# A change to a kernel

A Trainium2 kernel in Tile. Each change is traced through the code before it is run; then its result is given, and at the end why.

## The inputs

From the reference program:

~~~python
kernel_name = 'mk_decoder_preln_d2_seqx_r4_3a4373'
~~~

The reference program's inputs, by name, type and shape:

~~~text
x: float32 [16, 112, 256]
ctx_1024: float32 [16, 375, 256]
L0_attn_Wq: float32 [256, 256]
L0_attn_bq: float32 [256]
L0_attn_Wk: float32 [256, 256]
L0_attn_bk: float32 [256]
L0_attn_Wv: float32 [256, 256]
L0_attn_bv: float32 [256]
L0_attn_Wo: float32 [256, 256]
L0_attn_bo: float32 [256]
L0_xattn_W_Q: float32 [256, 256]
L0_xattn_b_Q: float32 [256]
L0_xattn_W_K: float32 [256, 256]
L0_xattn_b_K: float32 [256]
L0_xattn_W_V: float32 [256, 256]
L0_xattn_b_V: float32 [256]
L0_xattn_W_O: float32 [256, 256]
L0_xattn_b_O: float32 [256]
L0_ffn_gate_w: float32 [256, 16]
L0_ffn_gate_b: float32 [16]
L0_ffn_shared_wg: float32 [256, 128]
L0_ffn_shared_wu: float32 [256, 128]
L0_ffn_shared_wd: float32 [128, 256]
L0_ffn_experts_wg: float32 [16, 256, 128]
L0_ffn_experts_wu: float32 [16, 256, 128]
L0_ffn_experts_wd: float32 [16, 128, 256]
L1_attn_W_qkv: float32 [256, 3072]
L1_attn_W_out: float32 [1024, 256]
L1_xattn_g1: float32 [256]
L1_xattn_b1: float32 [256]
L1_xattn_g2: float32 [256]
L1_xattn_b2: float32 [256]
L1_xattn_Wq: float32 [256, 512]
L1_xattn_Wkv: float32 [256, 1024]
L1_xattn_Wout: float32 [512, 256]
L1_xattn_bout: float32 [256]
L1_ffn_router_w: float32 [256, 8]
L1_ffn_router_b: float32 [8]
L1_ffn_w_c_fc: float32 [8, 256, 1024]
L1_ffn_b_c_fc: float32 [8, 1, 1024]
L1_ffn_w_gate: float32 [8, 256, 1024]
L1_ffn_b_gate: float32 [8, 1, 1024]
L1_ffn_w_c_proj: float32 [8, 1024, 256]
L1_ffn_b_c_proj: float32 [8, 1, 256]
~~~

## The kernel

This version passes the check below. Parts that the changes do not touch are left out, as marked.

~~~python
from contextlib import ExitStack
import numpy as np
import concourse.bass as bass
import concourse.tile as tile
from concourse import mybir
from concourse._compat import with_exitstack
F32 = mybir.dt.float32
U32 = mybir.dt.uint32
AF = mybir.ActivationFunctionType
ALU = mybir.AluOpType
AX = mybir.AxisListType
PSUM = bass.MemoryType.PSUM
DRAM = bass.MemoryType.DRAM
B, L, D = 16, 112, 256
S = 375
KC = 125
NKC = S // KC
NT = B * L
E0 = 16
BLK = 128
NB0 = (2 * NT + E0 * (BLK - 1)) // BLK
NB_MEAN = 2 * NT // BLK + E0 // 2
E1, CAP, HF = 8, 33, 1024
HB = B // 2
P0 = 12
PB = CAP - P0
NA, NL = P0 * B, PB * B
RANKS = 4
EPS_LN = 1e-5
EPS_Z = 1e-6
BIG = 1e30
def _constants():
    p = np.arange(128)
    idx = (np.float32(np.pi / 2) * np.arange(1, L + 1, dtype=np.float32) / np.float32(L)).astype(np.float32)
    sin, cos = np.sin(idx), np.cos(idx)
    tok = np.zeros((128, 2), np.float32)
    tok[:L, 0], tok[:L, 1] = sin, cos
    both = 14.0 * (tok[:L].astype(np.float64) @ tok[:L].astype(np.float64).T)
    comp = np.zeros((128, L))
    comp[:L] = both
    sums = np.zeros((128, 2))
    sums[:L, 0] = both.sum(axis=0)
    sums[:L, 1] = 1 / tok[:L].astype(np.float64).sum(axis=1)
    half = np.arange(8)
    block = np.concatenate(
        [p[:, None] // 16 == np.arange(128)[None, :] // 16, p[:, None] // 16 == half[None, :]], axis=1
    )
    rows = lambda r: np.broadcast_to(np.asarray(r, np.float32)[None, :], (128, len(r)))
    parts = {
        "ident": np.eye(128),
        "tok": tok,
        "block": block,
        "comp": comp,
        "sums": sums,
        "one16": (p[:, None] % 32 == 16),
        "none_id": 2 * NT + p[:, None],
        "before": p[:, None] < np.arange(L)[None, :],
        "ones": np.ones((128, 128)),
# ... lines 59 to 65 stand in the diff
                & ((p[:, None] + 128 * i) // E0 < np.arange(B * E0)[None, :] // E0)
                for i in range(2)
            ],
            axis=1,
        ),
        "same": p[:, None] % E0 == np.arange(E0)[None, :],
        "full": rows(BLK * np.arange(NT // BLK)),
        "lower": rows((np.arange(E0)[None, :] < np.arange(E0)[:, None]).ravel()),
        "io_blk": rows(np.arange(NB0)),
        "row_id": 2 * p[:, None] + np.concatenate([2 * L * np.arange(B) + k for k in range(2)])[None, :],
    }
    at, out, o = {}, [], 0
    for name, a in parts.items():
        at[name] = (o, a.shape[1])
        out.append(np.asarray(a, np.float32))
        o += a.shape[1]
    return np.ascontiguousarray(np.concatenate(out, axis=1)), at
CONSTS, CONST_AT = _constants()
@with_exitstack
def tile_decoder(ctx: ExitStack, tc: tile.TileContext, t: dict, out: bass.AP):
    nc = tc.nc
    def pool(stack, name, bufs, **kw):
        return stack.enter_context(tc.tile_pool(name=name, bufs=bufs, **kw))
    cp = pool(ctx, "const", 1)
    xp = pool(ctx, "x", 1)
    sm = pool(ctx, "small", 3)
    wp = pool(ctx, "w", 1)
    banks = pool(ctx, "ps", 8, space=PSUM, reuse_waits="tile")
    dr = pool(ctx, "dram", 1, space=DRAM)
    def bank():
        return banks.tile([128, 512], F32, tag="B", name="pT")
    mm = nc.tensor.matmul
    def mm_sum(o, terms):
        for i, (l, r) in enumerate(terms):
            mm(o, l, r, start=(i == 0), stop=(i == len(terms) - 1))
    def bcast(ap, n):
        return ap.unsqueeze(len(ap.shape)).to_broadcast(list(ap.shape) + [n])
    def over(ap, n):
        return ap.unsqueeze(1).to_broadcast([ap.shape[0], n, ap.shape[1]])
    x = xp.tile([L, B, D], F32, tag="x", name="x_res")
    xnT = xp.tile([128, 2, NT], F32, tag="xnT", name="xnT")
    call = cp.tile([128, CONSTS.shape[1]], F32, tag="call", name="call")
    early = CONST_AT["before"][0]
    nc.scalar.dma_start(call[:, :early], t["consts"][:, :early])
# ... lines 110 to 114 left out
    def const(name, p=128):
        o, n = CONST_AT[name]
        return call[:p, o : o + n]
    ident = const("ident")
    ones = const("ones")
# ... lines 120 to 125 left out
    def load_w(at, parts):
        views, o = [], at
        for w in parts:
# ... lines 129 to 131 left out
            views.append(v)
# ... lines 133 to 184 left out
    def normed(dst, src, mv, r):
        nc.vector.tensor_scalar(dst, src, mv, r, ALU.subtract, ALU.mult)
    def rstd_pow(r, var):
        nc.gpsimd.tensor_scalar(r, var, EPS_LN, None, ALU.add)
        nc.gpsimd.tensor_tensor(r, r, power[: r.shape[0], : r.shape[1]], ALU.pow)
    def norm_one(lp, b, keep=None, affine=None, dst=None):
        if keep is None:
# ... lines 192 to 195 left out
        xn = lp.tile([L, D], F32, tag="xn", name="xn", bufs=2) if dst is None else dst
        stats_of(mv, x[:, b, :])
        rstd_pow(r, mv[:, 1:2])
        normed(xn, x[:, b, :], mv[:, 0:1], r)
        if affine is not None:
            mv2 = sm.tile([L, 2], F32, tag="nmv", name="nmv", bufs=4)
            r2 = sm.tile([L, 1], F32, tag="nr", name="nr", bufs=4)
            stats_of(mv2, xn)
            rstd_pow(r2, mv2[:, 1:2])
            normed(xn, xn, mv2[:, 0:1], r2)
        def to_xnT():
            pt = bank()
            for c in range(2):
                nc.tensor.transpose(pt[:, c * L : (c + 1) * L], xn[:, c * 128 : (c + 1) * 128], ident[:L, :L])
            if affine is None:
# ... lines 211 to 225 left out
    def top_two(lp, v, n, rev):
        nb = v.shape[1]
        bn = lambda name: lp.tile([L, nb, n], F32, tag=f"tt_{name}", name=name, bufs=1)
        b1 = lambda name: lp.tile([L, nb], F32, tag=f"tt_{name}", name=name, bufs=1)
        got = []
        cur = v
        for k in range(2):
            m, at, oh = b1(f"m{k}"), b1(f"at{k}"), bn(f"oh{k}")
            eq = bn("eq")
            nc.vector.tensor_reduce(m, cur, AX.X, ALU.max)
            nc.vector.tensor_tensor(eq, cur, bcast(m, n), ALU.is_equal)
            nc.vector.tensor_tensor(eq, eq, over(rev, nb), ALU.mult)
            nc.vector.tensor_reduce(at, eq, AX.X, ALU.max)
            nc.vector.tensor_tensor(oh, eq, bcast(at, n), ALU.is_equal)
            got.append((oh, m))
            if k == 0:
                cur = bn("rest")
                nc.vector.scalar_tensor_tensor(
# ... lines 244 to 247 left out
                    ALU.mult,
                    ALU.add,
# ... lines 250 to 272 left out
    def empty_rows():
        nc.gpsimd.memset(fill, 0.0)
        nc.gpsimd.tensor_copy(fill[:, D : D + 1], const("none_id"))
# ... lines 276 to 278 left out
    def swiglu(sp, pg, pu, n):
        sg = sp.tile([128, n], F32, tag=f"sg{n}", name="sg", bufs=3)
        nc.scalar.activation(sg, pg, AF.Silu)
        nc.vector.tensor_tensor(sg, sg, pu, ALU.mult)
        return sg
    AHEAD = (0, 4, 8, 12)
# ... lines 285 to 294 left out
    def norm_ahead(i):
        for j in range(NKC):
            n = AHEAD[i] * NKC + j
            normed(acxs[i][:, j, :], acxs[i][:, j, :], cmv[:, n, 0:1], cr[:, n : n + 1])
# ... lines 299 to 344 left out
    def take(n):
        for _ in range(n):
            ahead.pop(0)()
# ... lines 348 to 351 left out
    one16 = const("one16")
    kz, qz, va, mx = [], [], [], []
    def x0_buffers(p):
        i = len(kz)
        one = lambda shape, name: p.tile(shape, F32, tag=f"{name}{i}", name=f"{name}{i}")
        kz.append(one([128, NQ, S], "kz"))
        qz.append(one([128, NQ, L], "qz"))
        va.append(one([KC, NKC, 16, 32], "va"))
        mx.append(one([L, NQ, 4, 32], "mx"))
# ... lines 361 to 384 left out
    def prep_q(b):
# ... lines 386 to 393 left out
        for hf in range(2):
            nc.vector.tensor_scalar(
                qn[:, hf, :], pq[:, hf * L : (hf + 1) * L], vec(hf), 0.25, ALU.add, ALU.mult
# ... lines 397 to 406 left out
    def prep_v(b):
        cT = cTs.pop(b)
        for j in range(NKC):
            pv = bank()
            mm_sum(pv[:KC, :D], [(cT[:, c, j * KC : (j + 1) * KC], xwv[:, c, :]) for c in range(2)])
            nc.vector.tensor_tensor(
# ... lines 413 to 415 left out
                ALU.add,
            )
    x0_buffers(e0)
    with ExitStack() as ph:
        lp = pool(ph, "a0", 2)
# ... lines 421 to 427 left out
        tok, block = const("tok", L), const("block")
        heads = lambda a: a.rearrange("p (f h) -> p f h", f=2)
        qks, vas, v2s, qss, qfs, kvs, outs, mvs, xns = ({} for _ in range(9))
# ... lines 431 to 442 left out
        def norm0(b):
            mv, r = mvs.pop(b)
            xns[b] = lp.tile([L, D], F32, tag="xn", name="xn", bufs=3)
            normed(xns[b], x[:, b, :], mv[:, 0:1], r)
            nc.gpsimd.tensor_add(x[:, b, :], x[:, b, :], bo2[:, 0, :])
        def norm0_T(b):
            xn = xns.pop(b)
            pt = bank()
            for c in range(2):
                nc.tensor.transpose(pt[:, c * L : (c + 1) * L], xn[:, c * 128 : (c + 1) * 128], ident[:L, :L])
            nc.scalar.copy(xnT[:, :, b * L : (b + 1) * L], pt[:, : 2 * L].rearrange("p (c l) -> p c l", l=L))
        def project0(b):
# ... lines 455 to 460 left out
            nc.vector.tensor_tensor(qkf, pqk[:L, :], bqkv[:, 0:2, :].rearrange("p i d -> p (i d)"), ALU.add)
# ... lines 462 to 464 left out
            nc.vector.tensor_tensor(va, pv[:L, :D], bqkv[:, 2, :], ALU.add)
            nc.gpsimd.tensor_tensor(qk, qk, bcast(top, 16), ALU.subtract)
            nc.scalar.activation(qkf, qkf, AF.Exp)
            qks[b], vas[b] = qk, va
        def by_place(b):
# ... lines 470 to 475 left out
            nc.vector.tensor_reduce(tot, qk[:, 16:, :], AX.X, ALU.add)
            nc.vector.reciprocal(tot, tot)
            rs = sm.tile([L, 2, 16], F32, tag="a0rs", name="rs", bufs=2)
            nc.vector.tensor_tensor(rs, bcast(tok, 16), over(tot, 2), ALU.mult)
            v2 = lp.tile([L, 2, 2, 136], F32, tag="v2", name="v2")
            nc.scalar.copy(v2[:, :, :, 128:], rs.rearrange("p s (f h) -> p f s h", f=2))
            for s, e in enumerate((nc.vector, nc.gpsimd)):
                e.tensor_tensor(
                    v2[:, :, s, :128].rearrange("p f (h m) -> p f h m", m=16),
                    va.rearrange("p (f h m) -> p f h m", f=2, m=16),
                    bcast(heads(rs[:, s, :]), 16),
                    ALU.mult,
                )
            qss[b], v2s[b] = qs, v2
        def features(b):
            qs, v2, qk = qss.pop(b), v2s.pop(b), qks.pop(b)
# ... lines 492 to 500 left out
            for f in range(2):
# ... lines 502 to 509 left out
                nc.vector.tensor_tensor(
                    kv[:, f, :, :136], pk[:, :272].rearrange("p (s n) -> p s n", s=2), over(block, 2), ALU.mult
                )
            qfs[b] = qf
        def branches(b):
            qf, kv, va = qfs.pop(b), kv2[b % 2], vas.pop(b)
# ... lines 516 to 518 left out
            mm(pc[:L, :D], const("comp", L), va, start=True, stop=True)
            o3 = po[:L, :288].rearrange("p (f n) -> p f n", n=144)
            sums = const("sums", L)
# ... lines 522 to 524 left out
            zt = o3[:, :, 128:136]
            nc.vector.tensor_scalar(sq, o3[:, :, 136:], sums[:, 1:2], None, ALU.mult)
            nc.vector.scalar_tensor_tensor(zs[0], sq, EPS_Z, zt, ALU.mult, ALU.max)
            nc.vector.scalar_tensor_tensor(zs[1], sq, sums[:, 0:1], zt, ALU.mult, ALU.add)
            nc.vector.reciprocal(z, z)
# ... lines 530 to 533 left out
            nc.vector.tensor_tensor(
                a[:, 0, :].rearrange("p (f h m) -> p f h m", f=2, m=16),
                o3[:, :, :128].rearrange("p f (h m) -> p f h m", m=16),
                bcast(heads(sh[:, 0, :]), 16),
                ALU.mult,
            )
            nc.vector.tensor_tensor(
                a[:, 1, :].rearrange("p (h m) -> p h m", m=16),
                pc[:L, :D].rearrange("p (h m) -> p h m", m=16),
                bcast(sh[:, 1, :], 16),
                ALU.mult,
# ... lines 545 to 547 left out
        def out_T0(b):
            a = outs.pop(b)
# ... lines 550 to 594 left out
    with ExitStack() as ph:
        lp = pool(ph, "x0", 2)
# ... lines 597 to 609 left out
        mvs, xns = {}, {}
# ... lines 611 to 616 left out
        def norm(b, dst=None):
            mv, r = mvs.pop(b)
            xn = lp.tile([L, D], F32, tag="xn", name="xn", bufs=2) if dst is None else dst
            normed(xn, x[:, b, :], mv[:, 0:1], r)
            xns[b] = xn
        def norm_T(b):
            xn = xns.pop(b)
            pt = bank()
            for c in range(2):
                nc.tensor.transpose(pt[:, c * L : (c + 1) * L], xn[:, c * 128 : (c + 1) * 128], ident[:L, :L])
# ... lines 627 to 630 left out
        def scores(b, g):
            ps = [bank() for _ in range(4)]
# ... lines 633 to 639 left out
        def shifted(b, g):
# ... lines 641 to 643 left out
            nc.vector.tensor_tensor(qm, pm[:, :L], qz[b % 2][:, g, :], ALU.add)
            return qm
        def weights(b, g, qm):
            pw = [bank() for _ in range(4)]
# ... lines 648 to 658 left out
            for i in range(4):
                nc.scalar.activation(pr[:, i, :], pw[i][:KC, : NKC * L], AF.Exp)
# ... lines 661 to 676 left out
        def divide(b):
            oq = oqs.pop(b)
# ... lines 679 to 683 left out
            nc.vector.reciprocal(rd, p3[:, :, 16])
            o = lp.tile([L, D], F32, tag="o", name="o")
            nc.vector.tensor_tensor(
                o.rearrange("p (h d) -> p h d", d=16), p3[:, :, :16], bcast(rd, 16), ALU.mult
            )
            os_[b] = o
        def out_T(b):
            o = os_.pop(b)
# ... lines 692 to 701 left out
        def logits(b):
            pl = bank()
            mm_sum(pl[:L, :E0], [(xT(c, b), gate_w[:, c, :]) for c in range(2)])
            nc.vector.tensor_tensor(lg[:, b, :], pl[:L, :E0], gate_b, ALU.add)
# ... lines 706 to 715 left out
        with tc.manual_schedule(engines={E.PE, E.DVE, E.Pool, E.SP}):
# ... lines 717 to 737 left out
            for n, (b, g) in enumerate(quads):
# ... lines 739 to 753 left out
                if b:
# ... lines 755 to 760 left out
                    if g == 3:
                        out_proj(b - 1, oT.pop(b - 1))
# ... lines 763 to 781 left out
                if behind is not None:
# ... lines 783 to 801 left out
    with ExitStack() as ph:
        lp = pool(ph, "f0", 2)
# ... lines 804 to 826 left out
        kap.append(pool(ph, "ahead", 2))
        with tc.manual_schedule(engines={mybir.EngineType.PE, mybir.EngineType.DVE}):
            lgf = lg.rearrange("p b n -> p (b n)")
            nc.scalar.activation(lgf, lgf, AF.Exp, scale=-1.0)
            nc.vector.tensor_scalar(lgf, lgf, 1.0, None, ALU.add)
            nc.vector.reciprocal(lgf, lgf)
            (oh0, v0), (oh1, v1) = top_two(l1, lg, E0, const("rev16", L))
            flat = lambda a: a.rearrange("p b n -> p (b n)")
            both = one([L, B * E0], "both")
            nc.vector.tensor_add(both, flat(oh0), flat(oh1))
# ... lines 837 to 847 left out
            later = const("later").rearrange("p (i n) -> p i n", i=2)
            mm_sum(
                pr[:L, : B * E0],
                [(const("before", L), both)] + [(cnt[:, i, :], later[:, i, :]) for i in range(2)],
            )
            pn = bank()
            mm_sum(pn[:L, :E0], [(cnt[:, i, :], const("same")) for i in range(2)])
            tot = one([L, B], "tot")
            meta = one([L, 2, B, 2], "meta")
            nc.vector.tensor_add(tot, v0, v1)
            nc.vector.reciprocal(tot, tot)
            nc.vector.tensor_copy(meta[:, :, :, 0], const("row_id", L).rearrange("p (k b) -> p k b", k=2))
            for k, v in enumerate((v0, v1)):
# ... lines 861 to 865 left out
            nc.vector.tensor_tensor(
                nt, over(const("full", L), E0), bcast(pn[:L, :E0], NT // BLK), ALU.is_lt
            )
            nb, sb, end = one([L, E0], "nb"), one([L, E0], "sb"), one([L, E0], "end")
            nc.vector.tensor_reduce(nb, nt, AX.X, ALU.add)
            lo = one([L, E0, E0], "lo")
            nc.vector.tensor_tensor(
                lo, const("lower", L).rearrange("p (e f) -> p e f", f=E0), over(nb, E0), ALU.mult
            )
            nc.vector.tensor_reduce(sb, lo, AX.X, ALU.add)
            pos = one([L, B, E0], "pos")
            nc.vector.scalar_tensor_tensor(
                pos, over(sb, B), float(BLK), pr[:L, : B * E0].rearrange("p (b n) -> p b n", n=E0), ALU.mult, ALU.add
            )
            slots = []
            for k, o in enumerate((oh0, oh1)):
                at, su = one([L, B], f"at{k}"), l1.tile([L, B], U32, tag=f"su{k}", name=f"su{k}")
                nc.vector.tensor_tensor(o, o, pos, ALU.mult)
                nc.vector.tensor_reduce(at, o, AX.X, ALU.add)
                nc.vector.tensor_copy(su, at)
                slots.append(su)
            nc.vector.tensor_add(end, sb, nb)
            eb = l1.tile([1, NB0, E0], F32, tag="eb", name="eb")
            nc.vector.tensor_tensor(
                eb, over(end[:1], NB0), bcast(const("io_blk", 1), E0), ALU.is_le
            )
            ebs = l1.tile([1, NB0], F32, tag="ebs", name="ebs")
            nc.vector.tensor_reduce(ebs, eb, AX.X, ALU.add)
            nc.vector.tensor_scalar(ebs, ebs, float(E0 - 1), 768.0, ALU.min, ALU.mult)
# ... lines 895 to 898 left out
            def scatter(group, dst, at, src):
# ... lines 900 to 905 left out
                tc.declare_no_dep(i, group=group, reason="rows of their own")
                tc.add_to_no_dep_group(group, i)
                names[group].append(i.name)
            def after_all(group, i):
                for n in names[group]:
                    tc.add_manual_dep(
                        i.ins, n, mybir.DependencyInfo(mybir.DependencyClass.Sync, mybir.DependencyReason.DATA), reason="rows"
                    )
            def rows_to(k, g):
                for b in range(4 * g, 4 * g + 4):
                    scatter("xg", xg, slots[k][:, b : b + 1], xrow[:, b, :])
# ... lines 917 to 925 left out
        with tc.manual_schedule(engines={mybir.EngineType.PE, mybir.EngineType.DVE}):
            xbs, xTs, cols, acts, aTs = {}, {}, {}, {}, {}
            def fetch(j):
                if j < stop:
# ... lines 930 to 933 left out
                    if j in (12, 17, 22):
                        with tc.issue_after(got.ins):
                            w_qkv.extend(load_w(2 * WR + 2048 * i, [t["L1_attn_W_qkv"][i]]))
# ... lines 937 to 942 left out
            def up(j):
                cols[j] = nc.tensor.value_load(ebi[0:1, j : j + 1], min_val=0, max_val=(E0 - 1) * 768)
                xt = xTs.pop(j)
# ... lines 946 to 951 left out
            def turn_act(j):
                pt = bank()
                nc.tensor.transpose(pt[:, :BLK], acts.pop(j), ident)
                aTs[j] = lp.tile([128, BLK], F32, tag="aT", name="aT", bufs=3)
                nc.scalar.copy(aTs[j], pt[:, :BLK])
            def down(j):
                xb = xbs.pop(j)
                po = bank()
                mm(po[:, :D], aTs.pop(j), ew[:, bass.ds(cols.pop(j) + 512, D)], start=True, stop=True)
                os_ = lp.tile([BLK, D], F32, tag="os", name="os", bufs=8)
                nc.scalar.activation(os_, po[:, :D], AF.Copy, scale=xb[:, D + 1 : D + 2])
                to = lp.tile([BLK, 1], U32, tag="to", name="to", bufs=8)
                own = lp.tile([BLK, 1], F32, tag="own", name="own", bufs=8)
                nc.vector.tensor_scalar(own, xb[:, D : D + 1], 2.0 * NT - 0.5, float(j * BLK), ALU.is_gt, ALU.mult)
                nc.vector.tensor_tensor(to, own, xb[:, D : D + 1], ALU.add)
                scatter("yo", yo, to[:, 0:1], os_[:, :])
# ... lines 968 to 990 left out
    rp = pool(ctx, "route", 1)
    cxp = pool(cstack, "cx", 2)
    ffn1_units = []
    for a in range(RANKS):
        ffn1_units += [(0, 2 * a), (0, 2 * a + 1), (1, a)]
    ffn1_more = [(1, r) for r in range(RANKS, E1)]
    FFN1_W = [t["L1_ffn_w_c_fc"], t["L1_ffn_w_gate"], t["L1_ffn_w_c_proj"]]
    def load_ffn1(n, ks=(0, 1, 2)):
        units = ffn1_units + ffn1_more
        if n >= len(units):
            return
        by_rank, e = units[n]
        o = (n + 1) % 2 * WR
        if 0 in ks:
            w_ffn1[n] = []
            if by_rank:
                ids[e] = nc.sync.value_load(rank_ids[0][0:1, e : e + 1], min_val=0, max_val=E1 - 1)
        for k in ks:
            w = FFN1_W[k]
            c, m = w.shape[1] // 128, w.shape[2]
            at = o + k * 2 * HF
            v = w_all[:, at : at + c * m].rearrange("p (c n) -> p c n", c=c)
            if by_rank:
                nc.sync.dma_start(v, w[bass.ds(ids[e], 1)].rearrange("e (c p) n -> p (e c) n", p=128))
            else:
                nc.sync.dma_start(v, rows_of(w[e]))
            w_ffn1[n].append(v)
    w_ffn1, ids, rank_ids = {}, {}, []
    mv1 = cp.tile([L, B, 2], F32, tag="mv1", name="mv1")
    r1 = cp.tile([L, B], F32, tag="r1", name="r1")
    lg1 = cp.tile([L, B, E1], F32, tag="lg1", name="lg1")
    prob = [cp.tile([L, B], F32, tag=f"prob{k}", name=f"prob{k}") for k in range(2)]
    place = [cp.tile([L, B], F32, tag=f"place{k}", name=f"place{k}") for k in range(2)]
    pos1 = [rp.tile([L, B], F32, tag=f"pos1{k}", name=f"pos1{k}") for k in range(2)]
    exp1 = [rp.tile([L, B], F32, tag=f"exp1{k}", name=f"exp1{k}") for k in range(2)]
    need = rp.tile([L, E1], F32, tag="need", name="need")
    nc.gpsimd.memset(need, 0.0)
    first_in = rp.tile([128, 2, E1, P0, B], F32, tag="first_in", name="first_in")
    more_in = w_all[:, 2 * WR : 2 * WR + 2 * E1 * NL]
    more_at = more_in.rearrange("p (c e s b) -> p c e s b", c=2, e=E1, b=B)
    def logits1(b):
        pl = bank()
        mm_sum(pl[:L, :E1], [(xT(c, b), router_w[:, c, :]) for c in range(2)])
        nc.vector.tensor_tensor(lg1[:, b, :], pl[:L, :E1], router_b, ALU.add)
# ... lines 1035 to 1046 stand in the diff
            before = const("before", L)
            mm_sum(pc[:L, : 4 * E1], [(before, oh[0])])
# ... lines 1049 to 1057 stand in the diff
                    tmp, o3, pc[:L, 4 * k * E1 : 4 * (k + 1) * E1].rearrange("p (b n) -> p b n", n=E1), ALU.mult
                )
                nc.vector.tensor_reduce(pos, tmp, AX.X, ALU.add)
# ... lines 1061 to 1075 stand in the diff
        dm, xn = made
        for c in range(2):
            pe = bank()
            mm(pe[:, : E1 * CAP], xn[:, c * 128 : (c + 1) * 128], dm, start=True, stop=True)
            src = pe[:, : E1 * CAP].rearrange("p (e s) -> p e s", s=CAP)
# ... lines 1081 to 1094 stand in the diff
        lp = pool(ph, "a1", 2)
        w_q, w_k, w_v = w_qkv
        bout = lp.tile([L, D], F32, tag="bout", name="bout", bufs=1)
        nc.gpsimd.dma_start(bout, t["L1_xattn_bout"].partition_broadcast(L))
        rows = lambda k: slice(64 * k, 64 * k + 64)
        late = []
        def evac(n, dst, src):
            if n % 2:
                nc.scalar.copy(dst, src)
            else:
                nc.vector.tensor_copy(dst, src)
        def project(oT, w, n_c, b, **ln):
            po = bank()
            mm_sum(po[:L, :D], [(oT[:, c, :], w[:, c, :]) for c in range(n_c)])
            nc.vector.tensor_add(x[:, b, :], x[:, b, :], po[:L, :D])
            late.append(norm_one(lp, b, **ln))
        qk1, v1 = {}, {}
        def pieces1(g):
            p, u = g // 2, g % 2
            def qk_piece(i, m0):
                if (i, m0) == (0, 0):
                    qk1[g] = lp.tile([128, 2, 4, 2 * L], F32, tag="qk", name="qk")
                w = w_q if i == 0 else w_k
                pq = bank()
                for m in range(2):
                    c0 = (4 * u + m0 + m) * 128
                    mm_sum(
                        pq[:, m * 2 * L : (m + 1) * 2 * L],
                        [(w[:, c, c0 : c0 + 128], xT(c, 2 * p, 2)) for c in range(2)],
                    )
                src = pq[:, : 4 * L].rearrange("p (m l) -> p m l", m=2)
                dst = qk1[g][:, i, m0 : m0 + 2, :]
                if i == 0:
                    nc.scalar.mul(dst, src, 0.125)
                else:
                    nc.vector.tensor_copy(dst, src)
            def v_piece(i):
                if i == 0:
                    v1[g] = lp.tile([L, 2, 512], F32, tag="v", name="v")
                pv = bank()
                mm_sum(pv[:L, :], [(xT(c, 2 * p + i), w_v[:, c, u * 512 : (u + 1) * 512]) for c in range(2)])
                evac(1, v1[g][:, i, :], pv[:L, :])
            return [lambda i=i, m0=m0: qk_piece(i, m0) for m0 in (0, 2) for i in range(2)] + [
                lambda i=i: v_piece(i) for i in range(2)
            ]
        def scores1(g, i):
            ps = [bank() for _ in range(2)]
            for s in range(4):
                for k in range(2):
                    q, kk = (qk1[g][rows(k), j, s, i * L : (i + 1) * L] for j in range(2))
# ... lines 1145 to 1147 left out
            for k in range(2):
                p3 = ps[k][:L, : 4 * L].rearrange("p (s n) -> p s n", n=L)
                nc.vector.tensor_reduce(top[:, k, :], p3, AX.X, ALU.max, negate=True)
                nc.vector.tensor_tensor(pr[:, k], p3, bcast(top[:, k, :], L), ALU.add)
            prf = pr.rearrange("p k s n -> p (k s n)")
            nc.scalar.activation(prf, prf, AF.Exp)
            den = sm.tile([L, 2, 4], F32, tag="den1", name="den", bufs=2)
            nc.vector.tensor_reduce(den, pr, AX.X, ALU.add)
            nc.vector.reciprocal(den, den)
            for k in range(2):
                nc.gpsimd.tensor_tensor(pr[:, k], pr[:, k], bcast(den[:, k, :], L), ALU.mult)
# ... lines 1159 to 1168 left out
        def values1(g, i, pT):
# ... lines 1170 to 1173 left out
            for s in range(4):
                for k in range(2):
                    h = 2 * s + k
                    mm(
                        po[rows(k), s * L : (s + 1) * L],
                        v1[g][:, i, h * 64 : (h + 1) * 64],
# ... lines 1180 to 1197 left out
        def c_piece(b, c):
            if c == 0:
                fetch(own.index(b) + 2)
                for j in range(NKC):
                    n = b * NKC + j
                    normed(cxs[b][:, j, :], cxs[b][:, j, :], cmv[:, n, 0:1], cr[:, n : n + 1])
# ... lines 1204 to 1228 left out
        def scores(b, u):
            ps = [bank() for _ in range(4)]
            for s in range(2):
                for k in range(2):
                    m = 2 * u + s
                    mm(
                        ps[2 * s + k][:L, :S],
                        qTs[b // 2][rows(k), m, (b % 2) * L : (b % 2 + 1) * L],
                        kTs[b][rows(k), m, :],
# ... lines 1238 to 1243 left out
            for i in range(4):
                nc.vector.tensor_reduce(top[:, i : i + 1], ps[i][:L, :S], AX.X, ALU.max, negate=True)
                nc.scalar.activation(
                    pr[:, i, :],
                    ps[i][:L, :S],
                    AF.Exp,
# ... lines 1250 to 1253 left out
                if i % 2:
                    nc.vector.reciprocal(den[:, i - 1 : i + 1], den[:, i - 1 : i + 1])
                    for n in (i - 1, i):
                        nc.gpsimd.tensor_scalar(pr[:, n, :], pr[:, n, :], den[:, n : n + 1], None, ALU.mult)
# ... lines 1258 to 1270 left out
        def values(b, u, pT):
# ... lines 1272 to 1274 left out
            for s in range(2):
                for j in range(NKC):
                    for k in range(2):
                        h = 4 * u + 2 * s + k
                        mm(
                            po[rows(k), s * L : (s + 1) * L],
# ... lines 1281 to 1291 left out
        def flush(n):
            while len(late) > n:
                late.pop(0)()
# ... lines 1295 to 1306 left out
        with tc.manual_schedule(engines={mybir.EngineType.PE}):
            for b in range(4):
                got = combine(b)
                late.append(norm_one(lp, b))
            with tc.issue_after(got):
                w_o, wkv, wq, wo = load_w(
                    0, [t[f"L1_{n}"] for n in ("attn_W_out", "xattn_Wkv", "xattn_Wq", "xattn_Wout")]
                )
                load_ffn1(0)
            flush(2)
            todo = [f for g in range(G) for f in pieces1(g)]
            do(todo[:9])
            todo = todo[9:] + x1_first
            flush(0)
            pr = scores1(0, 0)
            units = [(g, i) for g in range(G) for i in range(2)]
            for n, (g, i) in enumerate(units):
                nxt = scores1(*units[n + 1]) if n + 1 < len(units) else None
                k = 3 if n < 29 or n == 30 else 1
                if n == 0:
                    do(todo[:k])
                pT = turned1(pr)
                if n < 31:
                    flush(0)
                if n % 2 == 0 and n // 2 + 4 < B:
                    got = combine(n // 2 + 4)
                    late.append(norm_one(lp, n // 2 + 4))
                if n and units[n - 1][0] % 2:
                    b = 2 * (units[n - 1][0] // 2) + units[n - 1][1]
                    project(oT1.pop(b), w_o, 8, b, affine=(4, 6))
                if n == 25:
                    with tc.issue_after(got):
                        fetch(0)
                        fetch(1)
                if n == 30:
                    k_load(0)
                    v_load(0)
                if n:
                    do(todo[:k])
                todo = todo[k:]
                values1(g, i, pT)
                pr = nxt
            do(todo)
            pr = scores(0, 0)
            project(oT1.pop(B - 1), w_o, 8, B - 1, affine=(4, 6))
            after = []
            def routed(b):
# ... lines 1354 to 1363 stand in the diff
                pr = scores(*units[n + 1]) if n + 1 < len(units) else None
                if u == 0:
                    nc.gpsimd.tensor_add(x[:, b, :], x[:, b, :], bout)
                made = b + 1 < B and b + 1 not in AHEAD
                if made and u == 0 and b:
                    c_piece(b + 1, 0)
                    c_piece(b + 1, 1)
# ... lines 1371 to 1378 stand in the diff
                        after.append(lambda b=b - 1: routed(b))
                if u == 0 and b:
                    project(oT2.pop(b - 1), wo, 4, b - 1, keep=(mv1, r1))
                if b % 2 and b + 1 < B:
                    q_piece((b + 1) // 2, 2 * u)
                    q_piece((b + 1) // 2, 2 * u + 1)
                if made:
                    if u == 0:
                        k_piece(b + 1, 0)
                        k_piece(b + 1, 1)
                        v_piece(b + 1, 0)
                    else:
                        v_piece(b + 1, 1)
                        v_piece(b + 1, 2)
                        k_piece(b + 1, 2)
                        k_piece(b + 1, 3)
                values(b, u, pT)
        project(oT2.pop(B - 1), wo, 4, B - 1, keep=(mv1, r1), dst=xn15)
        load_ffn1(1)
        after.append(lambda: routed(B - 1))
        while len(after) > 1:
            after.pop(0)()
    cstack.close()
    with ExitStack() as ph:
        lp = pool(ph, "f1", 2)
        l1 = pool(ph, "f1one", 1)
        one = lambda shape, name: l1.tile(shape, F32, tag=name, name=name)
        NJ = HF // 128
        KA, KL = E1 * P0, RANKS * PB
        oT_first = xnT.rearrange("p c n -> p (c n)")[:, : 2 * B * KA].rearrange("p (c b s) -> p c b s", c=2, b=B)
        oT_more = one([128, 2, B, KL], "oT_more")
        units = ffn1_units + ffn1_more
        cols, hTs = {}, {}
        def ranks():
            pn = bank()
            mm(pn[:, :E1], ones[:L, :], need, start=True, stop=True)
            key, rank, ids_f = one([128, E1], "key"), one([128, E1], "rank"), one([128, E1], "ids_f")
            sq = lambda name: one([128, E1, E1], name)
            cmp, at_rank = sq("cmp"), sq("at_rank")
            io8 = const("io8")
            nc.vector.scalar_tensor_tensor(key, pn[:, :E1], float(E1), const("rev8"), ALU.mult, ALU.add)
            nc.vector.tensor_tensor(cmp, over(key, E1), bcast(key, E1), ALU.is_gt)
            nc.vector.tensor_reduce(rank, cmp, AX.X, ALU.add)
            nc.vector.tensor_tensor(at_rank, over(rank, E1), bcast(io8, E1), ALU.is_equal)
            nc.vector.tensor_tensor(cmp, at_rank, over(io8, E1), ALU.mult)
            nc.vector.tensor_reduce(ids_f, cmp, AX.X, ALU.add)
            u = lambda name, w: l1.tile([1, w], U32, tag=name, name=name)
            ids_u, cols_u, n_u = u("ids_u", E1), u("cols_u", E1), u("n_u", 1)
            nc.vector.tensor_copy(ids_u, ids_f[:1])
            nc.vector.tensor_scalar(cols_u, ids_f[:1], float(NL), None, ALU.mult)
            rank_ids.extend((ids_u, cols_u, n_u))
            has = one([1, E1], "has")
            nc.vector.tensor_scalar(has, key[:1], E1 + 0.5, None, ALU.is_gt)
            n_f = one([1, 1], "n_f")
            nc.vector.tensor_reduce(n_f, has, AX.X, ALU.add)
            nc.vector.tensor_copy(n_u, n_f)
            return rank, at_rank
        v_r = one([128, E1, 2 * NJ + 2], "v_r")
        def bias_of(r):
            def part(o, n, at):
                def f():
                    w = l1.tile([128, NJ, E1], F32, tag="vw", name="vw")
                    src = vT[:, at : at + E1 * n].rearrange("p (e j) -> p j e", j=n)
                    nc.vector.tensor_tensor(w[:, :n, :], src, over(ranked[1][:, r, :], n), ALU.mult)
                    nc.vector.tensor_reduce(v_r[:, r, o : o + n], w[:, :n, :], AX.X, ALU.add)
                return f
            return [part(0, NJ, 12), part(NJ, NJ, n_v), part(2 * NJ, 2, v_o)]
        idx = [one([L, B], f"idx{k}") for k in range(2)]
        def first_idx(k):
            lt = one([L, B], "lt")
            nc.vector.scalar_tensor_tensor(idx[k], exp1[k], float(P0), pos1[k], ALU.mult, ALU.add)
            nc.vector.tensor_scalar(lt, pos1[k], P0 - 0.5, None, ALU.is_lt)
            nc.vector.scalar_tensor_tensor(idx[k], idx[k], 1.0, lt, ALU.add, ALU.mult)
        def more_idx(k, group):
            lt, rk, w = one([L, B], "lt"), one([L, B], "rk"), one([L, B, E1], "rkw")
            nc.vector.tensor_tensor(w, over(const("io8", L), B), bcast(exp1[k], E1), ALU.is_equal)
            nc.vector.tensor_tensor(w, w, over(ranked[0][:L], B), ALU.mult)
            nc.vector.tensor_reduce(rk, w, AX.X, ALU.add)
            nc.vector.scalar_tensor_tensor(idx[k], rk, float(PB), pos1[k], ALU.mult, ALU.add)
            nc.vector.tensor_scalar(lt, pos1[k], P0 - 0.5, None, ALU.is_gt)
            nc.vector.scalar_tensor_tensor(idx[k], idx[k], float(P0 - 1 + group * KL), lt, ALU.subtract, ALU.mult)
        def share_jobs(to, width, made):
            slots = const("slots", L)[:, 1 : width + 1]
            at = {}
            def shares(g, k):
                w = lp.tile([L, 4, KA], F32, tag=f"share{k}", name=f"share{k}")
                at[g, k] = w[:, :, :width]
                bs = slice(4 * g, 4 * g + 4)
                nc.vector.tensor_tensor(at[g, k], over(slots, 4), bcast(idx[k][:, bs], width), ALU.is_equal)
                nc.vector.tensor_tensor(at[g, k], at[g, k], bcast(prob[k][:, bs], width), ALU.mult)
            def both(g):
                nc.vector.tensor_add(at[g, 0], at[g, 0], at[g, 1])
            def turned(g):
# ... lines 1472 to 1474 left out
                nc.scalar.copy(to[:width, 4 * g : 4 * g + 4, :].rearrange("p b l -> p (b l)"), pt[:width, : 4 * L])
            jobs = [lambda k=k: made(k) for k in range(2)]
            for g in range(B // 4):
                jobs += [lambda g=g: shares(g, 0), lambda g=g: shares(g, 1), lambda g=g: both(g)]
                jobs.append(lambda g=g: turned(g))
            return jobs
        def hidden(n, j):
            by_rank, e = units[n]
            wf, wg, _ = w_ffn1[n]
# ... lines 1484 to 1498 left out
            ps = [bank() for _ in range(2)]
# ... lines 1500 to 1504 left out
            nc.vector.scalar_tensor_tensor(hT[:, j, :N], ps[0][:, :N], bias[0], gt[:, :N], ALU.add, ALU.mult)
# ... lines 1506 to 1508 left out
        def outputs(n):
            by_rank, e = units[n]
            wo, hT = w_ffn1[n][2], hTs.pop(n)
            N = NL if by_rank else NA
            for m in range(2):
                po = bank()
                mm_sum(po[:, :N], [(wo[:, j, m * 128 : (m + 1) * 128], hT[:, j, :N]) for j in range(NJ)])
                if by_rank:
                    dst = oT_more[:, m, :, e % RANKS * PB : (e % RANKS + 1) * PB]
                    bias = v_r[:, e, 2 * NJ + m : 2 * NJ + m + 1]
                else:
                    dst, bias = oT_first[:, m, :, e * P0 : (e + 1) * P0], vec(v_o + 2 * e + m)
                nc.scalar.activation(
                    dst, po[:, :N].rearrange("p (s b) -> p b s", b=B), AF.Identity, bias=bias, scale=1.0
                )
        got = {}
        def turn_rows(oT, width, g):
            pt = bank()
            for i in range(2):
                for m in range(2):
                    o = (2 * i + m) * 128
                    nc.tensor.transpose(pt[:width, o : o + 128], oT[:, m, 2 * g + i, :], ident)
            got[g] = lp.tile([KA, 2, D], F32, tag="rows", name="rows", bufs=4)
            (nc.scalar.copy if g % 2 else nc.vector.tensor_copy)(
                got[g][:width].rearrange("p i d -> p (i d)"), pt[:width, : 2 * D]
            )
        def add_rows(share_T, width, g):
            rows = got.pop(g)
            po = bank()
            for i in range(2):
                mm(po[:L, i * D : (i + 1) * D], share_T[:width, 2 * g + i, :], rows[:width, i, :], start=True, stop=True)
            xb = x[:, 2 * g : 2 * g + 2, :].rearrange("p b d -> p (b d)")
            nc.vector.tensor_add(xb, xb, po[:L, :])
        def store(g):
            for i, e in enumerate((nc.sync, nc.scalar)):
                e.dma_start(out[2 * g + i], x[:, 2 * g + i, :])
        share_first, share_more = one([KA, B, L], "share_first"), one([KA, B, L], "share_more")
        G2 = B // 2
        def all_rows(oT, share_T, width, last=None):
            for g in range(G2 + 2):
                if g < G2:
                    turn_rows(oT, width, g)
                if g > 1:
                    add_rows(share_T, width, g - 2)
                    if last:
# ... lines 1554 to 1568 stand in the diff
            jobs += share_jobs(share_more, KL, lambda k: more_idx(k, 0))
            for n in range(len(ffn1_units) + 1):
                last = n == len(ffn1_units)
                if n:
                    load_ffn1(n + 1, (0, 1)) if n + 1 < len(ffn1_units) else None
                for j in range(1 if last else NJ):
                    if not last:
                        hidden(n, j)
                    if j == 0 and n:
                        outputs(n - 1)
                        load_ffn1(n + 1, (2,)) if n + 1 < len(ffn1_units) else None
                    if jobs:
                        jobs.pop(0)()
                    if n == len(ffn1_units) - 1 and j > 1:
                        for g in ((j - 2,) if j < 6 else (2 * j - 8, 2 * j - 7)):
                            turn_rows(oT_first, KA, g)
                            if g > 1:
                                add_rows(share_first, KA, g - 2)
            for g in range(G2 - 2, G2):
                add_rows(share_first, KA, g)
            all_rows(oT_more, share_more, KL, store)
        n_ranks = nc.values_load(rank_ids[2][0:1, 0:1], min_val=0, max_val=E1)
        with tc.If(n_ranks > RANKS):
            with tc.manual_schedule(engines={mybir.EngineType.DVE, mybir.EngineType.PE}):
                for r in range(RANKS, E1):
                    for f in bias_of(r):
                        f()
                for f in share_jobs(share_more, KL, lambda k: more_idx(k, 1)):
                    f()
                for i in range(len(ffn1_more)):
                    n = len(ffn1_units) + i
                    load_ffn1(n)
                    for j in range(NJ):
                        hidden(n, j)
                    outputs(n)
                all_rows(oT_more, share_more, KL, store)
_OUTS = [((B, L, D), "float32")]
def kernel(**inputs):
    import concourse.bacc as _bacc
    from concourse.bass_utils import run_bass_kernel_spmd as _run
    laid = {k: np.asarray(v) for k, v in inputs.items()}
    laid["L1_attn_W_qkv"] = laid["L1_attn_W_qkv"].reshape(D, 1024, 3).transpose(2, 0, 1)
    laid["consts"] = CONSTS
    nc = _bacc.Bacc("TRN2", target_bir_lowering=False, num_devices=1)
    arrays, args = {}, {}
    for name, a in laid.items():
        a = np.ascontiguousarray(a)
        arrays[f"in_{name}_dram"] = a
        args[name] = nc.dram_tensor(f"in_{name}_dram", a.shape, mybir.dt.from_np(a.dtype), kind="ExternalInput").ap()
    outs = [
        nc.dram_tensor(f"out_{i}_dram", shape, mybir.dt.from_np(np.dtype(dtype)), kind="ExternalOutput").ap()
# ... lines 1620 to 1625 left out
~~~

## The check

Each version is built for the chip and then run in the instruction-level simulator with its race detector on. The run must end, and the outputs must be finite and agree with the reference within bounds. A version can fail by a data race, a semaphore race, a deadlock, NaN or inf, wrong values, a read of memory that it has not written, or a refusal by the build. The simulator fills memory that was never written with NaN and refuses most reads of bytes that still belong to an earlier tile. Tile gives a tile its slot at its first write; tiles of one tag take their slots in the order in which the code first writes them, while other ready work may be reordered; a deadlock over slots is found when the kernel is built.

## Change 1, to the kernel above

~~~diff
--- before.py
+++ after.py
@@ -59,7 +59,7 @@
         "rev16": rows(E0 - np.arange(E0)),
         "rev8": rows(E1 - np.arange(E1)),
         "io8": rows(np.arange(E1)),
-        "slots": rows(np.arange(E1 * CAP)),
+        "slots": rows(np.arange(E1 * CAP + 1)),
         "later": np.concatenate(
             [
                 ((p[:, None] + 128 * i) % E0 == np.arange(B * E0)[None, :] % E0)
@@ -1035,12 +1035,6 @@
     def route1(lp, q):
         bs = slice(4 * q, 4 * q + 4)
         (oh0, v0), (oh1, v1) = top_two(lp, lg1[:, bs, :], E1, const("rev8", L))
-        p0, ex = prob[0][:, bs], prob[1][:, bs]
-        nc.vector.tensor_sub(ex, v1, v0)
-        nc.scalar.activation(ex, ex, AF.Exp)
-        nc.vector.tensor_scalar(p0, ex, 1.0, None, ALU.add)
-        nc.vector.reciprocal(p0, p0)
-        nc.vector.tensor_mul(ex, ex, p0)
         oh = [o.rearrange("p b n -> p (b n)") for o in (oh0, oh1)]
         def places():
             pc = bank()
@@ -1049,9 +1043,8 @@
             mm_sum(pc[:L, 4 * E1 : 8 * E1], [(before, oh[1]), (ones[:L, :L], oh[0])])
             b1 = lambda name: lp.tile([L, 4], F32, tag=f"rt_{name}", name=name, bufs=1)
             tmp = lp.tile([L, 4, E1], F32, tag="rt_tmp", name="tmp", bufs=1)
-            sums = lp.tile([L, E1], F32, tag="rt_sums", name="sums", bufs=1)
             for k in range(2):
-                pos, ok, more = b1(f"pos{k}"), b1(f"ok{k}"), b1(f"more{k}")
+                pos, ok = b1(f"pos{k}"), b1(f"ok{k}")
                 o3 = (oh0, oh1)[k]
                 kept, ei = pos1[k][:, bs], exp1[k][:, bs]
                 nc.vector.tensor_tensor(
@@ -1061,15 +1054,27 @@
                 nc.vector.tensor_tensor(tmp, o3, over(const("io8", L), 4), ALU.mult)
                 nc.vector.tensor_reduce(ei, tmp, AX.X, ALU.add)
                 nc.vector.tensor_scalar(ok, pos, CAP - 0.5, None, ALU.is_lt)
-                nc.vector.tensor_scalar(kept, pos, float(CAP - 1), None, ALU.min)
-                nc.vector.scalar_tensor_tensor(pos, ei, float(CAP), kept, ALU.mult, ALU.add)
-                nc.vector.scalar_tensor_tensor(pos, pos, 1.0, ok, ALU.add, ALU.mult)
-                nc.vector.tensor_scalar(place[k][:, bs], pos, -1.0, None, ALU.add)
-                nc.vector.tensor_scalar(more, kept, P0 - 0.5, None, ALU.is_gt)
-                nc.vector.tensor_tensor(tmp, o3, bcast(more, E1), ALU.mult)
+                to = place[k][:, bs]
+                nc.vector.scalar_tensor_tensor(to, ei, float(CAP), pos, ALU.mult, ALU.add)
+                nc.vector.scalar_tensor_tensor(to, to, 1.0, ok, ALU.add, ALU.mult)
+                nc.gpsimd.tensor_scalar(kept, pos, float(CAP - 1), None, ALU.min)
+        def counts():
+            p0, ex = prob[0][:, bs], prob[1][:, bs]
+            nc.vector.tensor_sub(ex, v1, v0)
+            nc.scalar.activation(ex, ex, AF.Exp)
+            nc.vector.tensor_scalar(p0, ex, 1.0, None, ALU.add)
+            nc.vector.reciprocal(p0, p0)
+            nc.vector.tensor_mul(ex, ex, p0)
+            b1 = lambda name: lp.tile([L, 4], F32, tag=f"rt_{name}", name=name, bufs=1)
+            tmp = lp.tile([L, 4, E1], F32, tag="rt_tmp", name="tmp", bufs=1)
+            sums = lp.tile([L, E1], F32, tag="rt_sums", name="sums", bufs=1)
+            for k in range(2):
+                more = b1(f"more{k}")
+                nc.vector.tensor_scalar(more, pos1[k][:, bs], P0 - 0.5, None, ALU.is_gt)
+                nc.vector.tensor_tensor(tmp, (oh0, oh1)[k], bcast(more, E1), ALU.mult)
                 nc.vector.tensor_reduce(sums, tmp.rearrange("p b n -> p n b"), AX.X, ALU.add)
                 nc.vector.tensor_add(need, need, sums)
-        return places
+        return places, counts
     def dispatch1(lp, b, made=None):
         if made is None:
             return dispatch1(lp, b, slot_rows(lp, b))
@@ -1081,14 +1086,15 @@
             copy = nc.scalar.copy if c else nc.vector.tensor_copy
             copy(first_in[:, c, :, :, b], src[:, :, :P0])
             copy(more_at[:, c, :, :, b], src[:, :, P0:])
-    def slot_rows(lp, b):
-        slots = const("slots", L)
+    def slot_rows(lp, b, xn=None):
+        slots = const("slots", L)[:, 1:]
         dm = lp.tile([L, E1 * CAP], F32, tag="dm", name="dm", bufs=2)
         d1 = lp.tile([L, E1 * CAP], F32, tag="d1", name="d1", bufs=1)
         nc.vector.tensor_scalar(d1, slots, place[0][:, b : b + 1], None, ALU.is_equal)
         nc.vector.scalar_tensor_tensor(dm, slots, place[1][:, b : b + 1], d1, ALU.is_equal, ALU.add)
-        xn = lp.tile([L, D], F32, tag="xn", name="xn", bufs=2)
-        normed(xn, x[:, b, :], mv1[:, b, 0:1], r1[:, b : b + 1])
+        if xn is None:
+            xn = lp.tile([L, D], F32, tag="xn", name="xn", bufs=2)
+            normed(xn, x[:, b, :], mv1[:, b, 0:1], r1[:, b : b + 1])
         return dm, xn
     xn15 = w_all[:L, 3 * WR - D :]
     with ExitStack() as ph:
@@ -1354,10 +1360,11 @@
                 logits1(b)
                 if b % 4 == 3:
                     q = b // 4
-                    places = route1(rp, q)
+                    places, counts = route1(rp, q)
                     after.append(places)
                     if q < B // 4 - 1:
                         after.extend(lambda b=b: dispatch1(lp, b) for b in range(4 * q, 4 * q + 4))
+                    after.append(counts)
             units = [(b, u) for b in range(B) for u in range(2)]
             for n, (b, u) in enumerate(units):
                 pT = turned(pr)
@@ -1371,8 +1378,9 @@
                 if b + 1 in AHEAD and u == 0:
                     k_load(b + 1)
                     v_load(b + 1)
-                if after:
-                    after.pop(0)()
+                for _ in range(2 if len(after) > 2 else 1):
+                    if after:
+                        after.pop(0)()
                 if late and n:
                     flush(0)
                     if b:
@@ -1554,15 +1562,23 @@
                         last(g - 2)
         with tc.manual_schedule(engines={mybir.EngineType.DVE, mybir.EngineType.PE}):
             late.pop(0)()
-            while after:
+            xns = {}
+            for b in range(B - 4, B - 1):
+                xns[b] = lp.tile([L, D], F32, tag="xn", name="xn", bufs=3)
+                nc.gpsimd.tensor_scalar(
+                    xns[b], x[:, b, :], mv1[:, b, 0:1], r1[:, b : b + 1], ALU.subtract, ALU.mult
+                )
+            xns[B - 1] = xn15
+            while len(after) > 1:
                 after.pop(0)()
-            made = {b: slot_rows(lp, b) for b in (B - 4, B - 3)}
-            ranked = ranks()
+            made = {b: slot_rows(lp, b, xns[b]) for b in (B - 4, B - 3)}
             for b in range(B - 4, B):
                 dispatch1(lp, b, made.pop(b))
                 if b + 2 < B:
-                    made[b + 2] = slot_rows(lp, b + 2)
-            jobs = bias_of(0)
+                    made[b + 2] = slot_rows(lp, b + 2, xns[b + 2])
+            ranked = []
+            jobs = [after.pop(0), lambda: ranked.extend(ranks())]
+            jobs += bias_of(0)
             jobs += share_jobs(share_first, KA, first_idx)
             for r in range(1, RANKS):
                 jobs += bias_of(r)
~~~

### Trace

1. The diff, hunk by hunk:
 - The `slots` constant goes from 264 to 265 columns, so every later offset in `call` shifts by one.
 - `route1` loses the softmax lines. `places` writes `place` one-based and writes `kept` on GpSimd. A new `counts` holds the softmax (`prob`) and the `need` sums. Two callables are returned.
 - `slot_rows` takes an optional `xn` and uses `slots[:, 1:]`.
 - `routed` appends `places`, three or four dispatches for q < 3, then `counts`.
 - The unit loop pops up to two entries of `after`.
 - The f1 prologue gets `xns` (tag "xn", bufs=3) and `xn15`, `while len(after) > 1`, and the jobs `after.pop(0)` and `ranks()`.

2. Do the one-based numbers agree? `slots[:, 1:]` holds 1..264, width E1*CAP = 264. For ei=0, pos=0, ok=1, `to` is (0*33+0+1)*1 = 1, the first column. For ei=7, pos=32 it is 264, the last. With pos ≥ 33, ok=0 and `to`=0, which matches no column. The unclamped pos is harmless because ok zeroes the product. `share_jobs` slices `[:, 1 : width + 1]`, which still gives 1..96 and 1..84. `CONST_AT` is rebuilt from the shapes, so the shifted offsets follow.

3. Is the GpSimd `kept` legal? Both `kept` and `pos` are SBUF tiles, [112, 4] F32, with no PSUM operand. The write to `pos1[k][:, bs]` precedes the read in `counts` in code order, and Tile adds the cross-engine wait. The next write of the single-buffered `rt_pos` also waits for that reader.

4. Can `counts` read `oh0`, `v0` after the next `top_two` has asked for their bufs=1 slots? The queue by hand:
 - `project(b-1)` runs at (b,0), and the flush at (b,1) appends `routed(b-1)`. So routed(0) is appended at n=3 and popped at n=4, and routed(3) is popped at n=10.
 - n=10 leaves [places, d0, d1, d2, d3, counts].
 - n=11 pops places and d0, then appends r4.
 - n=12 pops d1 and d2. At n=13 the length is 3, so d3 and counts go, and r5 is appended.
 - n=14, 15, 16 pop r4, r5, r6. r7 comes at n=18.
 So counts of q=0 is at n=13, before `top_two` of q=1 at n=18. The middle quarter repeats this (n=18, counts at n=21), and so does q=2 (r11 at n=26, counts at n=29). No slot cycle arises here. Each dispatch also follows its `places`.

5. How does the loop end? At n=29 r13 is appended, giving [r12, r13]. n=30 pops r12. n=31 pops r13, and its flush appends r14. After the loop `after.append(lambda: routed(B - 1))` makes [r14, r15]. `while len(after) > 1` pops r14; 14 % 4 is 2, so it appends nothing. The phase ends with exactly [r15].

6. What does the f1 prologue do with [r15]? `late.pop(0)()` supplies xnT for b=15 and does not touch `after`. Then `while len(after) > 1:` tests 1 > 1, which is false, so the body never runs. The old `while after:` ran r15, which appended `places`, and ran that too. The new loop seems meant to keep back `counts`, but the one entry left is `routed(15)` itself. It has not yet called `route1(rp, 3)`, so neither `places` nor `counts` of q=3 exists.

7. Who writes `place[k][:, 12:16]` before `slot_rows(lp, 12, ...)`? The printed writer is only `to = place[k][:, bs]` inside `places`, for q=3 with bs = 12:16. That closure has not been created. `place` is allocated from the bufs=1 const pool under its own tags, and the other three calls write columns 0:4, 4:8 and 8:12. So `nc.vector.tensor_scalar(d1, slots, place[0][:, b : b + 1], None, ALU.is_equal)` with b=12 takes as pointer scalar a column that nothing has written. There is no later write to wait for either: Tile derives dependencies from accesses traced before the read.

8. Does the job list mend this later? `jobs = [after.pop(0), ...]` takes r15 itself. Run in `hidden`'s loop, it calls `logits1(15)` and `route1(rp, 3)` and appends `places` and `counts` to `after`, which nothing printed pops again. So `place`, `pos1`, `exp1` and `prob` for columns 12:16 stay unwritten for the whole kernel. `first_idx` then reads `pos1[k]` over all 16 columns, and `shares(3, k)` multiplies by `prob[k][:, 12:16]`. Those reads too meet columns that nothing has written, after the read of step 7.

9. The remaining places:
 - `ranks()` is job 1, run at n=0, j=1. `rank_ids[0]` is first read by `load_ffn1(2)` at n=1, and `ranked` is filled before `bias_of(0)` runs.
 - `xns[15] = xn15` is written by `project(..., dst=xn15)`. The width WR stands in omitted lines, so its distance from `more_in` is not summed.
 - The three "xn" tiles in f1 replace two, about 1 KiB more per partition. A total cannot be formed.
 - GpSimd `tensor_scalar` for `xns` has SBUF operands only, with mv1 and r1 for b = 12..14 written by the kept norms.

10. Weighing: the unwritten `place` column at b=12 is read on every schedule, since the queue length is fixed at build time. It comes before the reads of unwritten `pos1` and `prob`. The forecast is a failure by a read of never-written memory, with NaN in the output as the nearest alternative.

Verdict before the run: it reads memory that it has not written, or goes out of bounds (chance of passing: 3 in 100).

### Result

The version read memory that it had not written, or went out of bounds.

~~~text
RuntimeError: Attempt to read data for sbuf tensor place0_8820 (id: 1053) accessed memory that's uninitialized
~~~

## Trying a fix

Steps 6 and 7 found this: `place0_8820` is `place[0]`, whose columns 12:16 lack a writer because `while len(after) > 1` leaves `routed(15)` queued. The repair must run that entry once before the loop, which then runs `places` and keeps back `counts`.

~~~diff
--- before.py
+++ after.py
@@ -1570,4 +1570,5 @@
                 )
             xns[B - 1] = xn15
+            after.pop(0)()
             while len(after) > 1:
                 after.pop(0)()
~~~

The added pop runs `routed(15)`, giving [places, counts]; the loop runs `places`, and `after.pop(0)` takes `counts` as job 0, before `ranks()` reads `need` and before any `shares` reads `prob`. The remaining risk is what the first fault hid: `xn15` is now read after dispatches write `more_in`, 5376 columns. With WR likely 6144, `xn15` starts 5888 columns into that region and stays clear. A pass is likely. Chance of passing: 90 in 100.

The patched version passed the check.

The run confirms that the pop cures the fault: `places` now precedes `slot_rows`, and `counts` stays among the jobs, so no part of the change is given up. The forecast's WR of 6144 rests on left-out lines, and the pass does not establish that figure. No other printed place needs the same mending. The patched version was not run on a chip.

## Why change 1 failed

The simulator refuses this read of bytes that were never written; that is the check's rule, and Tile derives dependencies for a read only from accesses already traced. Before the change, `while after:` emptied the queue, including entries that a popped closure appended, so the last `routed` and its `places` always ran before `slot_rows`. The bound `> 1` spares whichever entry is left when the loop ends; here `routed(15)` is the only entry at its start, so the body never runs.

A run on a chip would be harmed too (not run): by the code, dispatch and combination of batches 12 to 15 would use whatever those bytes held.

The trace in hindsight. Step 6 decided it, and step 5's count of the queue holds.

Step 1 is false in "three or four dispatches for q < 3": `range(4 * q, 4 * q + 4)` always gives four, as step 4 lists.

Step 8's further consequence, the read of unwritten `prob`, was not seen: the failing run stopped at `place`, and in the patched version `places` and `counts` run. Step 9 left the `xn15` distance open because of left-out lines, and its "written by the kept norms" rests on left-out lines of `norm_one`. The patched version passed with the one-based slots, the GpSimd operands and the three `xn` tiles unchanged.

To carry over. When a change makes a loop hold back the last entry of a queue of deferred closures, run the queue through that loop, with the entries that popped closures append, and check which entry is left, and whether it, or a closure that it would append, makes a write that the next lines read.
